# A change to a kernel

A Trainium2 kernel in raw Bass for eight cores. Each change is traced through the code before it is run; then its result is given, and at the end why.

## The inputs

The reference program's inputs, by name, type and shape, before any split over the cores:

~~~text
L0_attn_x: float32 [8, 2048, 1024]
L0_attn_Wq: float32 [1024, 1024]
L0_attn_Wk: float32 [1024, 1024]
L0_attn_Wv: float32 [1024, 1024]
L0_attn_Wo: float32 [1024, 1024]
L0_ffn_Ws1: float32 [1024, 4096]
L0_ffn_bs1: float32 [4096]
L0_ffn_Ws2: float32 [2048, 1024]
L0_ffn_bs2: float32 [1024]
L0_ffn_We1: float32 [12, 1024, 6144]
L0_ffn_be1: float32 [12, 6144]
L0_ffn_We2: float32 [12, 3072, 1024]
L0_ffn_be2: float32 [12, 1024]
L0_ffn_Wr: float32 [1024, 12]
L0_ffn_br: float32 [12]
~~~

## The kernel

This version passes the check below. Parts that the changes do not touch are left out, as marked.

~~~python
import numpy as np
import ml_dtypes
import concourse.bass as bass
import concourse.mybir as mybir
from concourse.bass_utils import run_bass_kernel_spmd
F32 = mybir.dt.float32
BF16 = mybir.dt.bfloat16
I32 = mybir.dt.int32
ALU = mybir.AluOpType
AF = mybir.ActivationFunctionType
AX = mybir.AxisListType
T = 2048
D = 1024
NT = T // 128
NF = D // 128
NQ = 4
QT = 512
E = 12
HS = 2048
HR = 3072
NSC = HS // 128
NRC = HR // 128
TAU = 1.5
EPS_LN = 1e-5
EPS_AT = 1e-12
B = 256
NB = (2 * T + E * (B - 1)) // B
NCH = NRC + NRC // 2
FAR = 1.0e6
PLACE = [28, 29, 30, 24, 25, 26, 27] + list(range(8, 24)) + list(range(8)) + list(range(31, 36))
CF_EPS = 0
CF_EAT = 1
CF_PID = 2
CF_DESC = 3
CF_THR = CF_DESC + E
NTHR = T // B - 1
CF_LT = CF_THR + NTHR
CF_IOE = CF_LT + E * E
CF_BLK = CF_IOE + E
CF_BR = CF_BLK + NB
CF_BS1 = CF_BR + E
NCF = CF_BS1 + 2 * NSC
def build_program():
    nc = bass.Bass("TRN2", target_bir_lowering=False)
    x_in = nc.dram_tensor("x", [T, D], F32, kind="ExternalInput").ap()
    wat = nc.dram_tensor("wat", [4, 128, NF * D], F32, kind="ExternalInput").ap()
    ws1 = nc.dram_tensor("ws1", [NSC, 128, 2048], F32, kind="ExternalInput").ap()
    ws2 = nc.dram_tensor("ws2", [NSC // 2, 128, 2048], F32, kind="ExternalInput").ap()
    we = nc.dram_tensor("we", [E * NCH * 128, 2048], F32, kind="ExternalInput").ap()
    be1 = nc.dram_tensor("be1", [E * 128, 2 * NRC], F32, kind="ExternalInput").ap()
    be2 = nc.dram_tensor("be2", [E, D], F32, kind="ExternalInput").ap()
    wr = nc.dram_tensor("wr", [128, NF * E], F32, kind="ExternalInput").ap()
    cf_in = nc.dram_tensor("cf", [128, NCF], F32, kind="ExternalInput").ap()
    bs2_in = nc.dram_tensor("bs2", [128, D], F32, kind="ExternalInput").ap()
    cb_in = nc.dram_tensor("cb", [128, 7 * 128], BF16, kind="ExternalInput").ap()
    out = nc.dram_tensor("out", [T, D], F32, kind="ExternalOutput").ap()
    x1d = nc.dram_tensor("x1d", [T, D], F32, kind="Internal").ap()
    xn2d = nc.dram_tensor("xn2d", [T, D], BF16, kind="Internal").ap()
    yshd = nc.dram_tensor("yshd", [T, D], F32, kind="Internal").ap()
    xg = nc.dram_tensor("xg", [NB * B, D], BF16, kind="Internal").ap()
    yg = nc.dram_tensor("yg", [NB * B, D], F32, kind="Internal").ap()
    stack = []
    def enter(cm):
        h = cm.__enter__()
        stack.append(cm)
        return h
    def sb(name, cols, dtype):
        return enter(nc.sbuf_tensor("t_" + name, [128, cols], dtype))
    def release(mark):
        while len(stack) > mark:
            stack.pop().__exit__(None, None, None)
    def sem(name):
        return enter(nc.semaphore(name))
    bank = [enter(nc.psum_tensor(f"b{i}", [128, 512], F32)) for i in range(8)]
    bank16 = [b.ap().bitcast(BF16) for b in bank]
    s_const = sem("s_const")
    s_ones = sem("s_ones")
    s_zero = sem("s_zero")
    s_xgz = sem("s_xgz")
    s_wr = sem("s_wr")
    s_wat = [sem(f"s_wat{i}") for i in range(4)]
    s_x = [sem(f"s_xi{i}") for i in range(2)]
    s_lst = sem("s_lst")
    s_lag = sem("s_lag")
    s_lsd = sem("s_lsd")
    s_lrs = sem("s_lrs")
    s_xn = sem("s_xn")
    s_ttr = sem("s_ttr")
    s_tev = sem("s_tev")
    s_pj = sem("s_pj")
    s_exp = sem("s_exp")
    s_min = sem("s_min")
    s_elu = sem("s_elu")
    s_pv = sem("s_pv")
    s_vev = sem("s_vev")
    s_sc = sem("s_sc")
    s_scev = sem("s_scev")
    s_nd = sem("s_nd")
    s_rc = sem("s_rc")
    s_dv = sem("s_dv")
    s_sb = sem("s_sb")
    s_po = sem("s_po")
    s_yev = sem("s_yev")
    s_t = sem("s_t")
    s_x1 = sem("s_x1")
    s_xn2 = sem("s_xn2")
    s_x1st = sem("s_x1st")
    s_xn2st = sem("s_xn2st")
    s_rl = sem("s_rl")
    s_lg = sem("s_lg")
    s_rt = sem("s_rt")
    s_sig = sem("s_sig")
    s_pos = sem("s_pos")
    s_xs = [sem(f"s_xs{i}") for i in range(2)]
    s_scat = [sem(f"s_scat{i}") for i in range(2)]
    s_ws1 = sem("s_ws1")
    s_ws2 = sem("s_ws2")
    s_sup = sem("s_sup")
    s_sgel = sem("s_sgel")
    s_sact = sem("s_sact")
    s_sdn = sem("s_sdn")
    s_ysh = sem("s_ysh")
    s_yshst = [sem(f"s_yshst{i}") for i in range(2)]
    s_wc = [sem(f"s_wc{i}") for i in range(NCH)]
    s_bi = [sem(f"s_bi{i}") for i in range(2)]
    s_b2 = [sem(f"s_b2_{i}") for i in range(2)]
    s_xb = [sem(f"s_xb{i}") for i in range(2)]
    s_xtr = sem("s_xtr")
    s_xT = sem("s_xT")
    s_up = sem("s_up")
    s_gel = sem("s_gel")
    s_act = sem("s_act")
    s_dn = sem("s_dn")
    s_ye = sem("s_ye")
    s_yst = sem("s_yst")
    s_g = [sem(f"s_g{i}") for i in range(2)]
    s_ld = [sem(f"s_ld{i}") for i in range(2)]
    s_fa = sem("s_fa")
    s_fb = sem("s_fb")
    s_fst = sem("s_fst")
    s_fag = sem("s_fag")
    s_fsd = sem("s_fsd")
    s_frs = sem("s_frs")
    s_fn = sem("s_fn")
    s_fo = sem("s_fo")
    s_out = [sem(f"s_out{i}") for i in range(2)]
    cf = sb("cf", NCF, F32)
    bs2 = sb("bs2c", D, F32)
    cb = sb("cb", 7 * 128, BF16)
    wrb = sb("wrb", NF * E, BF16)
    lg = sb("lg", NT * E, F32)
    slot1 = sb("slot1", NT, I32)
    slot2 = sb("slot2", NT, I32)
    w1 = sb("w1", NT, F32)
    w2 = sb("w2", NT, F32)
    idxw = sb("idxw", NB, I32)
    idxb = sb("idxb", NB, I32)
    idxe = sb("idxe", NB, I32)
    st = sb("st", 48, F32)
    mv = sb("mv", 8, F32)
    sd = sb("sd", 4, F32)
    rs = sb("rs", 4, F32)
    bi = [sb(f"bi{i}", 2 * NRC, F32) for i in range(2)]
    xb0 = sb("xb0", 2 * D, BF16)
    xT0 = sb("xT0", NF * B, BF16)
    idb, ones, upper, mask4 = cb[:, 0:128], cb[:, 128:256], cb[:, 256:384], cb[:, 384:896]
    top = len(stack)
    xn2T = sb("xn2T", NF * T, BF16)
    low = len(stack)
    watt = sb("watt", 4 * NF * D, BF16)
    xq = [sb(f"xq{i}", 4 * D, F32) for i in range(2)]
    xnb = sb("xnb", 4 * D, BF16)
    xn2b = sb("xn2b", 4 * D, BF16)
    xnT = sb("xnT", NF * QT, BF16)
    qk = sb("qk", 2 * NF * QT, BF16)
    vA = sb("vA", 4 * 16 * 65, BF16)
    ktok = sb("ktok", D, BF16)
    scT = sb("scT", 4 * 512, BF16)
    att = sb("att", D, BF16)
    Sf = sb("Sf", 8 * 65, F32)
    Sb = sb("Sb", 8 * 65, BF16)
    eb = sb("eb", 2 * 512, BF16)
    rcp = sb("rcp", 16, F32)
    ysb = qk.ap().bitcast(F32)
    attnT = xnT
    release(low)
    ws1b = sb("ws1b", NSC * 2048, BF16)
    xs = [sb(f"xs{i}", 4 * D, BF16) for i in range(2)]
    sb("hole", 3 * 2048, BF16)
    ws2b = sb("ws2b", NSC * D, BF16)
    sact = sb("sact", NSC * 512, BF16)
    sga = sb("sga", 2 * 512, F32)
    ysh = sb("ysh", 2 * D, F32)
    ra = sb("ra", NT * E, F32)
    rb = sb("rb", NT * E, F32)
    oh1 = sb("oh1", NT * E, F32)
    oh2 = sb("oh2", NT * E, F32)
    mb = sb("mb", NT * E, BF16)
    rm = sb("rm", 4 * NT, F32)
    rn = sb("rn", NB * E, F32)
    ro = sb("ro", 4 * E, F32)
    rp = sb("rp", 4 * NB, F32)
    release(top)
    wexp = sb("wexp", NCH * 2048, BF16)
    xb = [xb0, sb("xb1", 2 * D, BF16)]
    xT = [xT0, sb("xT1", NF * B, BF16)]
    act = sb("act", NRC * B, BF16)
    ga = sb("ga", 3 * B, F32)
    yb = sb("yb", 2 * D, F32)
    b2 = [sb(f"b2_{i}", D, F32) for i in range(2)]
    release(top)
    g1 = [sb(f"g1_{i}", D, F32) for i in range(2)]
    g2 = [sb(f"g2_{i}", D, F32) for i in range(2)]
    fy = [sb(f"fy{i}", D, F32) for i in range(2)]
    fx = [sb(f"fx{i}", D, F32) for i in range(2)]
    def head(g, h):
        return 4 * (g // 2) + h, g % 2
    def head_rows(hh):
        return slice(64 * hh, 64 * hh + 64)
    def tensor_program(t):
        t.wait_ge(s_const, 48)
        def transpose8(bk, src, count):
            for j in range(8):
                i = t.transpose(bank16[bk][:, j * 128:(j + 1) * 128], src(j), idb)
            i.then_inc(count, 1)
        for q in range(NQ):
            for i in range(4):
                k = 16 * q + i
                t.wait_ge(s_xn, 4 * q + i + 1)
                if k >= 2:
                    t.wait_ge(s_tev, k - 1)
                transpose8(2 + k % 2, lambda j: xnb[:, i * D + j * 128:i * D + (j + 1) * 128], s_ttr)
            t.wait_ge(s_tev, 16 * q + 4)
            for u in range(16):
                m, f = u // 8, u % 8
                if f == 0:
                    t.wait_ge(s_wat[m], 64)
                if u >= 2:
                    t.wait_ge(s_elu, 16 * q + u - 1)
                elif q > 0:
                    t.wait_ge(s_yev, 8 * q - 1 + u)
                for j in range(NF):
                    c0 = m * 8192 + j * D + f * 128
                    i = t.matmul(bank[u % 2][:, :], watt[:, c0:c0 + 128], xnT[:, j * QT:(j + 1) * QT],
                                 start=(j == 0), stop=(j == NF - 1))
                i.then_inc(s_pj, 1)
            t.wait_ge(s_wat[2], 64)
            for g in range(8):
                i4, h = g // 2, g % 2
                if g >= 2:
                    t.wait_ge(s_vev, 8 * q + g - 1)
                else:
                    t.wait_ge(s_elu, 16 * q + 15 + g)
                for j in range(NF):
# ... lines 255 to 315 left out
            for g in range(8):
                i4, h = g // 2, g % 2
                if g >= 2:
                    t.wait_ge(s_yev, 8 * q + g - 1)
                else:
                    t.wait_ge(s_vev, 8 * q + 7 + g)
                for j in range(NF):
# ... lines 323 to 341 left out
        def prefix_counts():
            t.wait_ge(s_rt, 14)
            t.matmul(bank[6][:, 0:NT * E], upper, mb[:, :], start=True, stop=False)
            for j in range(NT - 1):
                m = NT - 1 - j
                t.matmul(bank[6][:, (j + 1) * E:NT * E].rearrange("p (a b) -> p a b", a=m), ones,
                         mb[:, j * E:(j + 1) * E].unsqueeze(1).to_broadcast([128, m, E]),
                         start=False, stop=(j == NT - 2))
            for j in range(NT):
                i = t.matmul(bank[7][:, 0:E], ones, mb[:, j * E:(j + 1) * E], start=(j == 0), stop=(j == NT - 1))
            i.then_inc(s_pos, 1)
        for q in range(NQ):
            for sc in range(NSC):
                u = NSC * q + sc
                if q == 0:
                    t.wait_ge(s_ws1, 16 * NSC)
                if u >= 2:
                    t.wait_ge(s_sact, u - 1)
                for ag in range(2):
                    for j in range(NF):
                        c0 = sc * 2048 + ag * 1024 + j * 128
                        i = t.matmul(bank[2 * (u % 2) + ag][:, :], ws1b[:, c0:c0 + 128],
                                     xn2T[:, j * T + q * QT:j * T + (q + 1) * QT],
                                     start=(j == 0), stop=(j == NF - 1))
                i.then_inc(s_sup, 1)
                if u == 3:
                    prefix_counts()
            t.wait_ge(s_sact, NSC * (q + 1))
            t.wait_ge(s_ws2, 16 * NSC // 2)
            for g in range(8):
                i4, h = g // 2, g % 2
                if 8 * q + g >= 2:
                    t.wait_ge(s_ysh, 8 * q + g - 1)
                for sc in range(NSC):
                    i = t.matmul(bank[4 + g % 2][:, :], sact[:, sc * 512 + i4 * 128:sc * 512 + (i4 + 1) * 128],
                                 ws2b[:, sc * D + h * 512:sc * D + h * 512 + 512],
                                 start=(sc == 0), stop=(sc == NSC - 1))
                i.then_inc(s_sdn, 1)
        def gather_T(s, tt):
            k = 2 * s + tt
            if tt == 0:
                t.wait_ge(s_xb[s % 2], 16 * (s // 2 + 1))
            if k > 0:
                t.wait_ge(s_xT, k)
            transpose8(3, lambda j: xb[s % 2][:, tt * D + j * 128:tt * D + (j + 1) * 128], s_xtr)
        gather_T(0, 0)
        gather_T(0, 1)
        for s in range(NB):
# ... lines 390 to 406 left out
            if s > 0:
                t.wait_ge(s_ye, 4 * s)
            else:
                t.wait_ge(s_ysh, 8 * NQ)
            for sc in range(NRC):
                if sc % 2 == 0:
# ... lines 413 to 421 left out
    def scalar_program(a):
        a.wait_ge(s_const, 48)
        eps = cf[:, CF_EPS:CF_EPS + 1]
        def tev(k, dst):
            a.wait_ge(s_ttr, k + 1)
            a.activation(dst, bank16[2 + k % 2].rearrange("p (j c) -> p j c", j=8), AF.Copy).then_inc(s_tev, 1)
        def ln_sqrt(k):
            a.wait_ge(s_lag, k + 1)
            a.activation(sd[:, :], mv.ap().rearrange("p (i two) -> p i two", two=2)[:, :, 1], AF.Sqrt,
                         bias=eps).then_inc(s_lsd, 1)
        xnT_v = xnT.ap().rearrange("p (j c) -> p j c", j=8)
        xn2T_v = xn2T.ap().rearrange("p (j c) -> p j c", j=8)
        for q in range(NQ):
            ln_sqrt(3 * q)
            for i in range(4):
# ... lines 437 to 446 left out
            for c in range(4):
# ... lines 448 to 450 left out
                a.activation(xnT_v[:, :, c * 128:(c + 1) * 128],
                             bank16[2 + (k + 1) % 2].rearrange("p (j c) -> p j c", j=8), AF.Identity,
                             bias=cf[:, CF_EAT:CF_EAT + 1]).then_inc(s_tev, 1)
            for g in range(8):
                i4, h = g // 2, g % 2
# ... lines 456 to 466 left out
        a.activation(w1[:, :], rm[:, 2 * NT:3 * NT], AF.Sigmoid, scale=1.0 / TAU).then_inc(s_sig, 1)
        for u in range(NQ * NSC):
            sc = u % NSC
            a.wait_ge(s_sup, u + 1)
            a.activation(sga[:, (u % 2) * 512:(u % 2) * 512 + 512], bank[2 * (u % 2) + 1][:, :], AF.Gelu,
                         bias=cf[:, CF_BS1 + NSC + sc:CF_BS1 + NSC + sc + 1]).then_inc(s_sgel, 1)
        def xT_ev(s, tt):
            k = 2 * s + tt
            a.wait_ge(s_xtr, k + 1)
            a.activation(xT[s % 2].ap().rearrange("p (j c) -> p j c", j=8)[:, :, tt * 128:(tt + 1) * 128],
                         bank16[3].rearrange("p (j c) -> p j c", j=8), AF.Copy).then_inc(s_xT, 1)
        xT_ev(0, 0)
        xT_ev(0, 1)
        a.wait_ge(s_sdn, 8 * NQ)
        a.wait_ge(s_yshst[0], 8 * NT)
        a.wait_ge(s_yshst[1], 8 * NT)
# ... lines 483 to 499 left out
    def vector_program(v):
        v.wait_ge(s_const, 48)
        v.memset(vA[:, :], 1.0).then_inc(s_ones, 1)
        def ln(k, src):
            for i in range(4):
                for h in range(2):
                    z = v.bn_stats(st[:, (2 * i + h) * 6:(2 * i + h) * 6 + 6], src(i)[:, h * 512:h * 512 + 512])
            z.then_inc(s_lst, 1)
            v.wait_ge(s_lst, k + 1)
            for i in range(4):
                z = v.bn_aggr(mv[:, 2 * i:2 * i + 2], st[:, 12 * i:12 * i + 12])
            z.then_inc(s_lag, 1)
            v.wait_ge(s_lsd, k + 1)
            v.reciprocal(rs[:, :], sd[:, :]).then_inc(s_lrs, 1)
            v.wait_ge(s_lrs, k + 1)
        def tile(buf, i):
            return buf[:, i * D:(i + 1) * D]
        for q in range(NQ):
            x = xq[q % 2]
            v.wait_ge(s_x[q % 2], 16 * (q // 2 + 1))
# ... lines 520 to 522 left out
            for i in range(4):
                v.tensor_scalar(tile(xnb, i), tile(x, i), mv[:, 2 * i:2 * i + 1], rs[:, i:i + 1], ALU.subtract,
                                ALU.mult).then_inc(s_xn, 1)
            for u in range(16):
                e2 = eb[:, (u % 2) * 512:(u % 2) * 512 + 512]
                v.wait_ge(s_exp, 16 * q + u + 1)
                v.tensor_scalar(e2, e2, 1.0, None, ALU.min, ALU.bypass).then_inc(s_min, 1)
                v.wait_ge(s_min, 16 * q + u + 1)
                v.scalar_tensor_tensor(qk[:, u * QT:(u + 1) * QT], bank[u % 2][:, :], 1.0, e2, ALU.add,
                                       ALU.max).then_inc(s_elu, 1)
            for c in range(4):
                n = 4 * q + c
                for g in range(4):
                    v.wait_ge(s_sc, 6 * n + g + 1)
                    v.tensor_tensor(scT[:, g * 512:(g + 1) * 512], bank[4 + g % 2][:, :], mask4,
                                    ALU.mult).then_inc(s_scev, 1)
                if n > 0:
                    v.wait_ge(s_tev, 16 * q + 4 + 2 * c if c > 0 else 16 * (q - 1) + 12)
                for g in range(4):
                    nd = bank[6 + g % 2][:, 0:260].rearrange("p (h e) -> p h e", h=4)
# ... lines 543 to 547 left out
                    v.tensor_tensor(att[:, g // 2 * 512:(g // 2 + 1) * 512].rearrange(
                        "p (h two e) -> p h two e", h=4, two=2)[:, :, g % 2, :], nd[:, :, 0:64],
                                    rcp[:, 4 * g:4 * g + 4].unsqueeze(2).to_broadcast([128, 4, 64]),
                                    ALU.mult).then_inc(s_dv, 1)
                if n < NT - 1:
                    for p in range(2):
                        v.wait_ge(s_sc, 6 * n + 5 + p)
                        sf = Sf[:, p * 260:(p + 1) * 260]
                        if n == 0:
                            v.tensor_copy(sf, bank[4 + p][:, 0:260]).then_inc(s_scev, 1)
                        else:
                            v.tensor_tensor(sf, sf, bank[4 + p][:, 0:260], ALU.add).then_inc(s_scev, 1)
                    for p in range(2):
                        v.wait_ge(s_scev, 6 * n + 5 + p)
# ... lines 562 to 564 left out
            for i in range(4):
                v.tensor_scalar(tile(ysb, i), tile(ysb, i), mv[:, 2 * i:2 * i + 1], rs[:, i:i + 1], ALU.subtract,
                                ALU.mult).then_inc(s_t, 1)
            for i in range(4):
                v.wait_ge(s_t, 4 * q + i + 1)
                v.tensor_tensor(tile(x, i), tile(x, i), tile(ysb, i), ALU.add).then_inc(s_x1, 1)
            v.wait_ge(s_x1, 4 * (q + 1))
            ln(3 * q + 2, lambda i: tile(x, i))
# ... lines 573 to 575 left out
            for i in range(4):
                v.tensor_scalar(tile(xn2b, i), tile(x, i), mv[:, 2 * i:2 * i + 1], rs[:, i:i + 1], ALU.subtract,
                                ALU.mult).then_inc(s_xn2, 1)
            for i in range(4):
                n = 4 * q + i
                v.wait_ge(s_rl, n + 1)
                v.tensor_tensor(lg[:, n * E:(n + 1) * E], bank[6 + n % 2][:, 0:E], cf[:, CF_BR:CF_BR + E],
                                ALU.add).then_inc(s_lg, 1)
        def by_tile(buf):
            return buf[:, 0:NT * E].rearrange("p (n e) -> p n e", n=NT)
        def per_tile(ap):
            return ap.unsqueeze(2).to_broadcast([128, NT, E])
        def per_expert(ap):
            return ap.unsqueeze(1).to_broadcast([128, NT, E])
        lg3, ra3, rb3, oh13, oh23 = by_tile(lg), by_tile(ra), by_tile(rb), by_tile(oh1), by_tile(oh2)
        desc = per_expert(cf[:, CF_DESC:CF_DESC + E])
        m1, m2, dd, rk = (rm[:, i * NT:(i + 1) * NT] for i in range(4))
        v.wait_ge(s_lg, NT)
        v.wait_ge(s_xn2st, 16 * NQ)
        v.wait_ge(s_x1st, 16 * NQ)
        v.wait_ge(s_tev, 16 * NQ)
        v.tensor_reduce(m1, lg3, AX.X, ALU.max).then_inc(s_rt, 1)
        v.wait_ge(s_rt, 1)
        v.tensor_tensor(ra3, lg3, per_tile(m1), ALU.is_equal).then_inc(s_rt, 1)
        v.wait_ge(s_rt, 2)
        v.tensor_tensor(rb3, ra3, desc, ALU.mult).then_inc(s_rt, 1)
        v.wait_ge(s_rt, 3)
        v.tensor_reduce(rk, rb3, AX.X, ALU.max).then_inc(s_rt, 1)
        v.wait_ge(s_rt, 4)
        v.tensor_tensor(oh13, rb3, per_tile(rk), ALU.is_equal).then_inc(s_rt, 1)
        v.wait_ge(s_rt, 5)
        v.scalar_tensor_tensor(ra[:, :], oh1[:, :], -1e30, lg[:, :], ALU.mult, ALU.add).then_inc(s_rt, 1)
        v.wait_ge(s_rt, 6)
        v.tensor_reduce(m2, ra3, AX.X, ALU.max).then_inc(s_rt, 1)
        v.wait_ge(s_rt, 7)
        v.tensor_tensor(rb3, ra3, per_tile(m2), ALU.is_equal).then_inc(s_rt, 1)
        v.wait_ge(s_rt, 8)
        v.tensor_tensor(ra3, rb3, desc, ALU.mult).then_inc(s_rt, 1)
        v.wait_ge(s_rt, 9)
        v.tensor_reduce(rk, ra3, AX.X, ALU.max).then_inc(s_rt, 1)
        v.wait_ge(s_rt, 10)
        v.tensor_tensor(oh23, ra3, per_tile(rk), ALU.is_equal).then_inc(s_rt, 1)
        v.tensor_tensor(dd, m1, m2, ALU.subtract).then_inc(s_rt, 1)
        v.wait_ge(s_rt, 12)
        v.tensor_tensor(mb[:, :], oh1[:, :], oh2[:, :], ALU.add).then_inc(s_rt, 1)
        v.wait_ge(s_sig, 1)
        v.tensor_scalar(w2[:, :], w1[:, :], -1.0, 1.0, ALU.mult, ALU.add).then_inc(s_rt, 1)
        cmp7 = rn[:, 0:E * NTHR].rearrange("p (e k) -> p e k", e=E)
        more, start = ro[:, 0:E], ro[:, E:2 * E]
        pre12 = rn[:, 0:E * E].rearrange("p (e k) -> p e k", e=E)
        cmpb = rn[:, 0:NB * E].rearrange("p (b e) -> p b e", b=NB)
        ebk, fw, same, again = (rp[:, i * NB:(i + 1) * NB] for i in range(4))
        def place_slots(part):
            if part == 0:
                v.wait_ge(s_pos, 1)
                v.tensor_tensor(cmp7, bank[7][:, 0:E].unsqueeze(2).to_broadcast([128, E, NTHR]),
                                cf[:, CF_THR:CF_THR + NTHR].unsqueeze(1).to_broadcast([128, E, NTHR]),
                                ALU.is_gt).then_inc(s_rt, 1)
                v.wait_ge(s_rt, 15)
                v.tensor_reduce(more, cmp7, AX.X, ALU.add).then_inc(s_rt, 1)
                v.wait_ge(s_rt, 16)
                v.tensor_tensor(pre12, more.unsqueeze(1).to_broadcast([128, E, E]),
                                cf[:, CF_LT:CF_LT + E * E].rearrange("p (e k) -> p e k", e=E), ALU.mult).then_inc(s_rt, 1)
                v.wait_ge(s_rt, 17)
                v.tensor_reduce(start, pre12, AX.X, ALU.add).then_inc(s_rt, 1)
            elif part == 1:
                v.wait_ge(s_rt, 18)
                v.tensor_tensor(start, start, cf[:, CF_IOE:CF_IOE + E], ALU.add).then_inc(s_rt, 1)
                v.wait_ge(s_rt, 19)
                v.scalar_tensor_tensor(ra3, per_expert(start), float(B),
                                       bank[6][:, 0:NT * E].rearrange("p (n e) -> p n e", n=NT), ALU.mult,
                                       ALU.add).then_inc(s_rt, 1)
                v.wait_ge(s_rt, 20)
                v.tensor_tensor(rb3, oh13, ra3, ALU.mult).then_inc(s_rt, 1)
                v.wait_ge(s_rt, 21)
                v.tensor_reduce(m1, rb3, AX.X, ALU.add).then_inc(s_rt, 1)
            elif part == 2:
                v.wait_ge(s_rt, 22)
                v.tensor_tensor(rb3, oh23, ra3, ALU.mult).then_inc(s_rt, 1)
                v.wait_ge(s_rt, 23)
                v.tensor_reduce(m2, rb3, AX.X, ALU.add).then_inc(s_rt, 1)
                v.wait_ge(s_rt, 24)
                v.tensor_copy(slot1[:, :], m1).then_inc(s_rt, 1)
                v.tensor_copy(slot2[:, :], m2).then_inc(s_rt, 1)
            elif part == 3:
                v.tensor_tensor(cmpb, cf[:, CF_BLK:CF_BLK + NB].unsqueeze(2).to_broadcast([128, NB, E]),
                                start.unsqueeze(1).to_broadcast([128, NB, E]), ALU.is_ge).then_inc(s_rt, 1)
                v.wait_ge(s_rt, 27)
                v.tensor_reduce(ebk, cmpb, AX.X, ALU.add).then_inc(s_rt, 1)
                v.wait_ge(s_rt, 28)
                v.tensor_scalar(idxe[:, :], ebk, -1.0, None, ALU.add, ALU.bypass).then_inc(s_rt, 1)
                v.tensor_scalar(fw, ebk, 128.0, -128.0, ALU.mult, ALU.add).then_inc(s_rt, 1)
            elif part == 4:
                v.wait_ge(s_rt, 30)
                v.tensor_scalar(idxb[:, :], fw, cf[:, CF_PID:CF_PID + 1], None, ALU.add, ALU.bypass).then_inc(s_rt, 1)
                v.tensor_scalar(same, ebk, float(NCH * 128), float(-NCH * 128), ALU.mult, ALU.add).then_inc(s_rt, 1)
                v.wait_ge(s_rt, 32)
                v.tensor_scalar(fw, same, cf[:, CF_PID:CF_PID + 1], None, ALU.add, ALU.bypass).then_inc(s_rt, 1)
                v.tensor_tensor(again[:, 1:NB], ebk[:, 1:NB], ebk[:, 0:NB - 1], ALU.is_equal).then_inc(s_rt, 1)
            elif part == 5:
                v.wait_ge(s_rt, 34)
                v.scalar_tensor_tensor(fw[:, 1:NB], again[:, 1:NB], FAR, fw[:, 1:NB], ALU.mult, ALU.add).then_inc(s_rt, 1)
                v.wait_ge(s_rt, 35)
                v.tensor_copy(idxw[:, :], fw).then_inc(s_rt, 1)
        for q in range(NQ):
            for sc in range(NSC):
                u = NSC * q + sc
                v.wait_ge(s_sgel, u + 1)
                v.scalar_tensor_tensor(sact[:, sc * 512:(sc + 1) * 512], bank[2 * (u % 2)][:, :],
                                       cf[:, CF_BS1 + sc:CF_BS1 + sc + 1], sga[:, (u % 2) * 512:(u % 2) * 512 + 512],
                                       ALU.add, ALU.mult).then_inc(s_sact, 1)
                if 4 <= u < 10:
                    place_slots(u - 4)
            for g in range(8):
                i4, h = g // 2, g % 2
                n = 4 * q + i4
                c0 = (n % 2) * D + h * 512
                v.wait_ge(s_sdn, 8 * q + g + 1)
                if n >= 2:
                    v.wait_ge(s_yshst[n % 2], 16 * (n // 2))
                v.tensor_tensor(ysh[:, c0:c0 + 512], bank[4 + g % 2][:, :], bs2[:, h * 512:h * 512 + 512],
                                ALU.add).then_inc(s_ysh, 1)
        v.wait_ge(s_yshst[0], 8 * NT)
        v.wait_ge(s_yshst[1], 8 * NT)
        for s in range(NB):
            for c in range(NRC):
                u = NRC * s + c
                v.wait_ge(s_gel, u + 1)
                v.scalar_tensor_tensor(act[:, c * B:(c + 1) * B], bank[u % 3][:, 0:B], bi[s % 2][:, c:c + 1],
                                       ga[:, (u % 3) * B:(u % 3 + 1) * B], ALU.add, ALU.mult).then_inc(s_act, 1)
            v.wait_ge(s_dn, 12 * (s + 1))
            v.wait_ge(s_b2[s % 2], 16 * (s // 2 + 1))
            if s > 0:
                v.wait_ge(s_yst, 16 * s)
            for tt in range(2):
                for h in range(2):
                    v.tensor_tensor(yb[:, tt * D + h * 512:tt * D + h * 512 + 512], bank[4 + 2 * tt + h][:, :],
                                    b2[s % 2][:, h * 512:h * 512 + 512], ALU.add).then_inc(s_ye, 1)
        for n in range(NT):
            i = n % 2
            y = fy[i][:, :]
            v.wait_ge(s_ld[i], 32 * (n // 2 + 1))
            v.wait_ge(s_g[i], 32 * (n // 2 + 1))
            v.scalar_tensor_tensor(y, g1[i][:, :], w1[:, n:n + 1], y, ALU.mult, ALU.add).then_inc(s_fa, 1)
            v.wait_ge(s_fa, n + 1)
            v.scalar_tensor_tensor(y, g2[i][:, :], w2[:, n:n + 1], y, ALU.mult, ALU.add).then_inc(s_fb, 1)
            v.wait_ge(s_fb, n + 1)
            v.bn_stats(st[:, 12 * i:12 * i + 6], fy[i][:, 0:512])
            v.bn_stats(st[:, 12 * i + 6:12 * i + 12], fy[i][:, 512:1024]).then_inc(s_fst, 1)
            v.wait_ge(s_fst, n + 1)
            v.bn_aggr(mv[:, 2 * i:2 * i + 2], st[:, 12 * i:12 * i + 12]).then_inc(s_fag, 1)
            v.wait_ge(s_fsd, n + 1)
            v.reciprocal(rs[:, i:i + 1], sd[:, i:i + 1]).then_inc(s_frs, 1)
            v.wait_ge(s_frs, n + 1)
            v.tensor_scalar(y, y, mv[:, 2 * i:2 * i + 1], rs[:, i:i + 1], ALU.subtract, ALU.mult).then_inc(s_fn, 1)
            v.wait_ge(s_fn, n + 1)
            v.tensor_tensor(y, y, fx[i][:, :], ALU.add).then_inc(s_fo, 1)
    def gpsimd_program(g):
        def cast(dst, src, count):
            g.dma_start(dst, src).then_inc(count, 16)
        for m in range(4):
            for k in range(4):
                cast(watt[:, m * 8192 + k * 2048:m * 8192 + (k + 1) * 2048], wat[m, :, k * 2048:(k + 1) * 2048], s_wat[m])
            if m == 0:
                cast(wrb[:, :], wr[:, :], s_wr)
        for sc in range(NSC):
            if sc == 0:
                g.wait_ge(s_pj, 16 * NQ - 8)
            elif sc == 4:
                g.wait_ge(s_pj, 16 * NQ)
            elif sc == 8:
                g.wait_ge(s_pv, 8 * NQ)
            elif sc == 12:
                g.wait_ge(s_po, 8 * NQ)
            cast(ws1b[:, sc * 2048:(sc + 1) * 2048], ws1[sc], s_ws1)
        g.wait_ge(s_x1st, 16 * NQ)
        g.wait_ge(s_xn2st, 16 * NQ)
        g.wait_ge(s_ttr, 16 * NQ)
        for k in range(NSC // 2):
            cast(ws2b[:, k * 2048:(k + 1) * 2048], ws2[k], s_ws2)
        g.wait_ge(s_rt, 36)
        g.wait_ge(s_xgz, 16 * NB)
        for q in range(NQ):
            g.wait_ge(s_xs[q % 2], 16 * (q // 2 + 1))
            for i in range(4):
                n = 4 * q + i
                for slot in (slot1, slot2):
                    g.indirect_dma_start(
                        out=xg, out_offset=bass.IndirectOffsetOnAxis(ap=slot[:, n:n + 1], axis=0),
                        in_=xs[q % 2][:, i * D:(i + 1) * D], in_offset=None).then_inc(s_scat[q % 2], 16)
        def bias_up(s):
            g.indirect_dma_start(out=bi[s % 2][:, :], out_offset=None, in_=be1,
                                 in_offset=bass.IndirectOffsetOnAxis(ap=idxb[:, s:s + 1], axis=0)).then_inc(s_bi[s % 2], 16)
        def bias_down(s):
            g.indirect_dma_start(out=b2[s % 2][:, :], out_offset=None, in_=be2,
                                 in_offset=bass.IndirectOffsetOnAxis(ap=idxe[:, s:s + 1], axis=0)).then_inc(s_b2[s % 2], 16)
        last_row = g.alloc_register("last_row")
        g.reg_mov(last_row, E * NCH * 128 - 1)
        bias_up(0)
        for s in range(NB):
            for c in range(NCH):
                if s == 0:
                    if c == 3:
                        g.wait_ge(s_scat[0], 16 * 16)
                        g.wait_ge(s_scat[1], 16 * 16)
                    elif 7 <= c <= 23:
                        g.wait_ge(s_sup, NSC * (NQ - 1) + min(c - 6, NSC))
                    elif c == 31:
                        g.wait_ge(s_sdn, 8 * NQ)
                elif c < NRC:
                    g.wait_ge(s_up, NRC * (s - 1) + c + 1)
                else:
                    g.wait_ge(s_dn, 12 * (s - 1) + c - NRC + 1)
                g.indirect_dma_start(out=wexp[:, PLACE[c] * 2048:(PLACE[c] + 1) * 2048], out_offset=None, in_=we,
                                     in_offset=bass.IndirectOffsetOnAxis(ap=idxw[:, s:s + 1], axis=0),
                                     element_offset=c * 128 * 2048, bounds_check=last_row,
                                     oob_is_err=False).then_inc(s_wc[c], 16)
            if s == 0:
                g.wait_ge(s_yshst[0], 8 * NT)
                g.wait_ge(s_yshst[1], 8 * NT)
                bias_down(0)
            if s + 1 < NB:
                if s > 0:
                    g.wait_ge(s_ye, 4 * s)
                bias_up(s + 1)
                bias_down(s + 1)
        g.wait_ge(s_yst, 16 * NB)
        for n in range(NT):
            i = n % 2
            if n >= 2:
                g.wait_ge(s_fb, n - 1)
            for slot, dst in ((slot1, g1), (slot2, g2)):
                g.indirect_dma_start(out=dst[i][:, :], out_offset=None, in_=yg,
                                     in_offset=bass.IndirectOffsetOnAxis(ap=slot[:, n:n + 1], axis=0)).then_inc(s_g[i], 16)
    def sync_program(s):
        s.dma_start(cf[:, :], cf_in[:, :]).then_inc(s_const, 16)
        s.dma_start(cb[:, :], cb_in[:, :]).then_inc(s_const, 16)
        s.dma_start(bs2[:, :], bs2_in[:, :]).then_inc(s_const, 16)
        def quarter(dram, q):
            return dram[q * QT:(q + 1) * QT, :].rearrange("(i p) d -> p i d", p=128)
        def tiles(buf):
            return buf.ap().rearrange("p (i d) -> p i d", i=4)
        for q in range(2):
            s.dma_start(tiles(xq[q]), quarter(x_in, q)).then_inc(s_x[q], 16)
        s.wait_ge(s_zero, 1)
        for b in range(NB):
            s.dma_start(xg[b * B:(b + 1) * B, :].rearrange("(p i) d -> p (i d)", p=128),
                        xn2T[:, 0:2 * D]).then_inc(s_xgz, 16)
        for q in range(NQ):
            s.wait_ge(s_x1, 4 * (q + 1))
            s.dma_start(quarter(x1d, q), tiles(xq[q % 2])).then_inc(s_x1st, 16)
            s.wait_ge(s_xn2, 4 * (q + 1))
            s.dma_start(quarter(xn2d, q), tiles(xn2b)).then_inc(s_xn2st, 16)
            if q + 2 < NQ:
                s.wait_ge(s_x1st, 16 * (q + 1))
                s.dma_start(tiles(xq[q % 2]), quarter(x_in, q + 2)).then_inc(s_x[q % 2], 16)
        s.wait_ge(s_xn2st, 16 * NQ)
        s.wait_ge(s_tev, 16 * NQ)
        s.wait_ge(s_x1st, 16 * NQ)
        for q in range(2):
            s.dma_start(tiles(xs[q]), quarter(xn2d, q)).then_inc(s_xs[q], 16)
        for q in range(2, NQ):
            s.wait_ge(s_scat[q % 2], 128)
            s.dma_start(tiles(xs[q % 2]), quarter(xn2d, q)).then_inc(s_xs[q % 2], 16)
        for n in range(NT):
            if n == 8:
                s.wait_ge(s_scat[0], 256)
                s.wait_ge(s_scat[1], 256)
                s.dma_start(xb[0].ap().rearrange("p (i d) -> p i d", i=2),
                            xg[0:B, :].rearrange("(i p) d -> p i d", p=128)).then_inc(s_xb[0], 16)
            s.wait_ge(s_ysh, 2 * n + 2)
            s.dma_start(yshd[n * 128:(n + 1) * 128, :], ysh[:, (n % 2) * D:(n % 2 + 1) * D]).then_inc(s_yshst[n % 2], 16)
        def block_rows(dram, b):
            return dram[b * B:(b + 1) * B, :].rearrange("(i p) d -> p i d", p=128)
        s.wait_ge(s_yshst[0], 8 * NT)
        s.wait_ge(s_yshst[1], 8 * NT)
        s.dma_start(xb[1].ap().rearrange("p (i d) -> p i d", i=2), block_rows(xg, 1)).then_inc(s_xb[1], 16)
        for b in range(NB):
            if b + 2 < NB:
                s.wait_ge(s_xtr, 2 * (b + 1))
                s.dma_start(xb[b % 2].ap().rearrange("p (i d) -> p i d", i=2),
                            block_rows(xg, b + 2)).then_inc(s_xb[b % 2], 16)
            s.wait_ge(s_ye, 4 * (b + 1))
            s.dma_start(block_rows(yg, b), yb.ap().rearrange("p (i d) -> p i d", i=2)).then_inc(s_yst, 16)
        s.wait_ge(s_yst, 16 * NB)
        for n in range(NT + 2):
            i = n % 2
            if n >= 2:
                m = n - 2
                s.wait_ge(s_fo, m + 1)
                s.dma_start(out[m * 128:(m + 1) * 128, :], fy[i][:, :]).then_inc(s_out[i], 16)
            if n < NT:
                if n >= 2:
                    s.wait_ge(s_out[i], 16 * (n // 2))
                s.dma_start(fy[i][:, :], yshd[n * 128:(n + 1) * 128, :]).then_inc(s_ld[i], 16)
                s.dma_start(fx[i][:, :], x1d[n * 128:(n + 1) * 128, :]).then_inc(s_ld[i], 16)
        s.wait_ge(s_out[0], 16 * NT // 2)
        s.wait_ge(s_out[1], 16 * NT // 2)
    blk = nc.Block()
    block = blk.__enter__()
    @block.tensor
    def _(t):
        tensor_program(t)
    @block.vector
    def _(v):
        vector_program(v)
    @block.scalar
    def _(a):
        scalar_program(a)
    @block.gpsimd
    def _(g):
        g.memset(xn2T[:, 0:2 * D], 0.0).then_inc(s_zero, 1)
        gpsimd_program(g)
    @block.sync
    def _(s):
        sync_program(s)
    blk.__exit__(None, None, None)
    release(0)
    return nc
_CACHED = {}
def _consts(bs1, br):
    cf = np.zeros((128, NCF), dtype=np.float32)
    cf[:, CF_EPS] = EPS_LN
    cf[:, CF_EAT] = EPS_AT
    cf[:, CF_PID] = np.arange(128)
    cf[:, CF_DESC:CF_DESC + E] = np.arange(E, 0, -1)
    cf[:, CF_THR:CF_THR + NTHR] = B * np.arange(1, NTHR + 1)
    cf[:, CF_LT:CF_LT + E * E] = np.tril(np.ones((E, E)), -1).reshape(-1)
    cf[:, CF_IOE:CF_IOE + E] = np.arange(E)
    cf[:, CF_BLK:CF_BLK + NB] = np.arange(NB)
    cf[:, CF_BR:CF_BR + E] = br
    cf[:, CF_BS1:CF_BS1 + 2 * NSC] = bs1.reshape(2 * NSC, 128).T
    return cf
def _bf16_consts():
    cb = np.zeros((128, 7 * 128), dtype=np.float32)
    cb[:, 0:128] = np.eye(128)
    cb[:, 128:256] = 1.0
    cb[:, 256:384] = np.triu(np.ones((128, 128)), 1)
    for i in range(4):
        cb[:, 384 + i * 128:384 + (i + 1) * 128] = np.triu(np.ones((128, 128)))
    return cb.astype(ml_dtypes.bfloat16)
def _by_rows(w):
    k, n = w.shape
    return np.ascontiguousarray(w.reshape(k // 128, 128, n).transpose(1, 0, 2).reshape(128, -1))
def _gated(w, n):
    return w.reshape(NF, 128, 2, n, 128).transpose(3, 1, 2, 0, 4).reshape(n, 128, 2048)
def _down(w, n):
    return w.reshape(n // 2, 2, 128, D).transpose(0, 2, 1, 3).reshape(n // 2, 128, 2048)
def kernel(L0_attn_x, L0_attn_Wq, L0_attn_Wk, L0_attn_Wv, L0_attn_Wo,
# ... lines 925 to 937 left out
    shared = {
        "wat": np.stack([_by_rows(np.asarray(w, np.float32).T)
                         for w in (L0_attn_Wq, L0_attn_Wk, L0_attn_Wv, L0_attn_Wo)]),
        "ws1": np.ascontiguousarray(_gated(np.asarray(L0_ffn_Ws1, np.float32), NSC)),
        "ws2": np.ascontiguousarray(_down(np.asarray(L0_ffn_Ws2, np.float32), NSC)),
        "we": we.reshape(E * NCH * 128, 2048),
        "be1": np.ascontiguousarray(be1.reshape(E, 2 * NRC, 128).transpose(0, 2, 1).reshape(E * 128, 2 * NRC)),
        "be2": np.ascontiguousarray(np.asarray(L0_ffn_be2, np.float32)),
        "wr": _by_rows(np.asarray(L0_ffn_Wr, np.float32)),
        "cf": _consts(np.asarray(L0_ffn_bs1, np.float32), np.asarray(L0_ffn_br, np.float32)),
        "bs2": np.ascontiguousarray(np.broadcast_to(np.asarray(L0_ffn_bs2, np.float32)[None, :], (128, D))),
        "cb": _bf16_consts(),
    }
# ... lines 951 to 958 left out
~~~

## The check

Each version is built for the chip and then run in the instruction-level simulator with its race detector on. The run must end, and the outputs must be finite and agree with the reference within bounds. A version can fail by a data race, a semaphore race, a deadlock, NaN or inf, wrong values, a read of memory that it has not written, or a refusal by the build. The simulator fills memory that was never written with NaN and refuses most reads of bytes that still belong to an earlier tile.

## Change 1, to the kernel above

~~~diff
--- before.py
+++ after.py
@@ -110,6 +110,7 @@
     s_lg = sem("s_lg")
     s_rt = sem("s_rt")
     s_sig = sem("s_sig")
+    s_sp = sem("s_sp")
     s_pos = sem("s_pos")
     s_xs = [sem(f"s_xs{i}") for i in range(2)]
     s_scat = [sem(f"s_scat{i}") for i in range(2)]
@@ -198,7 +199,7 @@
     mb = sb("mb", NT * E, BF16)
     rm = sb("rm", 4 * NT, F32)
     rn = sb("rn", NB * E, F32)
-    ro = sb("ro", 4 * E, F32)
+    ro = sb("ro", 4 * E + 1, F32)
     rp = sb("rp", 4 * NB, F32)
     release(top)
     wexp = sb("wexp", NCH * 2048, BF16)
@@ -621,7 +622,9 @@
         v.wait_ge(s_sig, 1)
         v.tensor_scalar(w2[:, :], w1[:, :], -1.0, 1.0, ALU.mult, ALU.add).then_inc(s_rt, 1)
         cmp7 = rn[:, 0:E * NTHR].rearrange("p (e k) -> p e k", e=E)
-        more, start = ro[:, 0:E], ro[:, E:2 * E]
+        more, start, lone, extra = (ro[:, i * E:(i + 1) * E] for i in range(4))
+        used = ro[:, 4 * E:4 * E + 1]
+        lower = cf[:, CF_LT:CF_LT + E * E].rearrange("p (e k) -> p e k", e=E)
         pre12 = rn[:, 0:E * E].rearrange("p (e k) -> p e k", e=E)
         cmpb = rn[:, 0:NB * E].rearrange("p (b e) -> p b e", b=NB)
         ebk, fw, same, again = (rp[:, i * NB:(i + 1) * NB] for i in range(4))
@@ -634,11 +637,24 @@
                 v.wait_ge(s_rt, 15)
                 v.tensor_reduce(more, cmp7, AX.X, ALU.add).then_inc(s_rt, 1)
                 v.wait_ge(s_rt, 16)
-                v.tensor_tensor(pre12, more.unsqueeze(1).to_broadcast([128, E, E]),
-                                cf[:, CF_LT:CF_LT + E * E].rearrange("p (e k) -> p e k", e=E), ALU.mult).then_inc(s_rt, 1)
+                v.tensor_scalar(lone, more, 0.0, None, ALU.is_equal, ALU.bypass).then_inc(s_sp, 1)
+                v.tensor_reduce(used, more, AX.X, ALU.add).then_inc(s_sp, 1)
+                v.wait_ge(s_sp, 2)
+                v.tensor_tensor(pre12, lone.unsqueeze(1).to_broadcast([128, E, E]), lower, ALU.mult).then_inc(s_sp, 1)
+                v.wait_ge(s_sp, 3)
+                v.tensor_reduce(start, pre12, AX.X, ALU.add).then_inc(s_sp, 1)
+                v.wait_ge(s_sp, 4)
+                v.tensor_scalar(extra, start, used, float(NB - E), ALU.add, ALU.is_lt).then_inc(s_sp, 1)
+                v.wait_ge(s_sp, 5)
+                v.tensor_tensor(extra, extra, lone, ALU.mult).then_inc(s_sp, 1)
+            elif part == 1:
+                v.wait_ge(s_sp, 6)
+                v.tensor_tensor(more, more, extra, ALU.add).then_inc(s_sp, 1)
+                v.wait_ge(s_sp, 7)
+                v.tensor_tensor(pre12, more.unsqueeze(1).to_broadcast([128, E, E]), lower, ALU.mult).then_inc(s_rt, 1)
                 v.wait_ge(s_rt, 17)
                 v.tensor_reduce(start, pre12, AX.X, ALU.add).then_inc(s_rt, 1)
-            elif part == 1:
+            elif part == 2:
                 v.wait_ge(s_rt, 18)
                 v.tensor_tensor(start, start, cf[:, CF_IOE:CF_IOE + E], ALU.add).then_inc(s_rt, 1)
                 v.wait_ge(s_rt, 19)
@@ -649,7 +665,7 @@
                 v.tensor_tensor(rb3, oh13, ra3, ALU.mult).then_inc(s_rt, 1)
                 v.wait_ge(s_rt, 21)
                 v.tensor_reduce(m1, rb3, AX.X, ALU.add).then_inc(s_rt, 1)
-            elif part == 2:
+            elif part == 3:
                 v.wait_ge(s_rt, 22)
                 v.tensor_tensor(rb3, oh23, ra3, ALU.mult).then_inc(s_rt, 1)
                 v.wait_ge(s_rt, 23)
@@ -657,7 +673,7 @@
                 v.wait_ge(s_rt, 24)
                 v.tensor_copy(slot1[:, :], m1).then_inc(s_rt, 1)
                 v.tensor_copy(slot2[:, :], m2).then_inc(s_rt, 1)
-            elif part == 3:
+            elif part == 4:
                 v.tensor_tensor(cmpb, cf[:, CF_BLK:CF_BLK + NB].unsqueeze(2).to_broadcast([128, NB, E]),
                                 start.unsqueeze(1).to_broadcast([128, NB, E]), ALU.is_ge).then_inc(s_rt, 1)
                 v.wait_ge(s_rt, 27)
@@ -665,14 +681,14 @@
                 v.wait_ge(s_rt, 28)
                 v.tensor_scalar(idxe[:, :], ebk, -1.0, None, ALU.add, ALU.bypass).then_inc(s_rt, 1)
                 v.tensor_scalar(fw, ebk, 128.0, -128.0, ALU.mult, ALU.add).then_inc(s_rt, 1)
-            elif part == 4:
+            elif part == 5:
                 v.wait_ge(s_rt, 30)
                 v.tensor_scalar(idxb[:, :], fw, cf[:, CF_PID:CF_PID + 1], None, ALU.add, ALU.bypass).then_inc(s_rt, 1)
                 v.tensor_scalar(same, ebk, float(NCH * 128), float(-NCH * 128), ALU.mult, ALU.add).then_inc(s_rt, 1)
                 v.wait_ge(s_rt, 32)
                 v.tensor_scalar(fw, same, cf[:, CF_PID:CF_PID + 1], None, ALU.add, ALU.bypass).then_inc(s_rt, 1)
                 v.tensor_tensor(again[:, 1:NB], ebk[:, 1:NB], ebk[:, 0:NB - 1], ALU.is_equal).then_inc(s_rt, 1)
-            elif part == 5:
+            elif part == 6:
                 v.wait_ge(s_rt, 34)
                 v.scalar_tensor_tensor(fw[:, 1:NB], again[:, 1:NB], FAR, fw[:, 1:NB], ALU.mult, ALU.add).then_inc(s_rt, 1)
                 v.wait_ge(s_rt, 35)
@@ -684,7 +700,7 @@
                 v.scalar_tensor_tensor(sact[:, sc * 512:(sc + 1) * 512], bank[2 * (u % 2)][:, :],
                                        cf[:, CF_BS1 + sc:CF_BS1 + sc + 1], sga[:, (u % 2) * 512:(u % 2) * 512 + 512],
                                        ALU.add, ALU.mult).then_inc(s_sact, 1)
-                if 4 <= u < 10:
+                if 4 <= u < 11:
                     place_slots(u - 4)
             for g in range(8):
                 i4, h = g // 2, g % 2
@@ -759,6 +775,7 @@
             g.wait_ge(s_xs[q % 2], 16 * (q // 2 + 1))
             for i in range(4):
                 n = 4 * q + i
+                g.wait_ge(s_sup, min(12 + 2 * n, NSC) if n < 3 else NSC + 2 * (n - 2))
                 for slot in (slot1, slot2):
                     g.indirect_dma_start(
                         out=xg, out_offset=bass.IndirectOffsetOnAxis(ap=slot[:, n:n + 1], axis=0),
~~~

### Trace

1. The diff, hunk by hunk.
 - `s_sp = sem("s_sp")`: one new semaphore.
 - `ro` grows from 48 to 49 F32 columns, so `rp` may move by a few bytes.
 - `more, start, lone, extra` become the four 12-column slices of `ro`, `used` is column 48, and `lower` names the CF_LT table.
 - Part 0 now computes `lone`, `used`, a first `pre12`, a first `start`, and `extra` twice, counted on `s_sp` 1 to 6.
 - A new part 1 adds `extra` into `more` (`s_sp` 7), then does the old `pre12` and `start` (`s_rt` 17, 18).
 - Old parts 1 to 5 become 2 to 6, and the guard becomes `4 <= u < 11`.
 - GpSimd: each token tile n of the scatter loop gains a wait on `s_sup`.

2. Space. NCF = 249, NB = 27. Permanent buffers: 996 + 4096 + 1792 + 192 + 768 + 128 + 128 + 324 + 256 + 384 + 4096 + 4096 = 17256 bytes. `xn2T` 32768 gives 50024. Second phase: `ws1b` 65536, `xs` 16384, hole 12288, `ws2b` 32768, `sact` 16384, `sga` 4096, `ysh` 8192 reach 205672. Then `ra`..`oh2` 3072, `mb` 384, `rm` 256, `rn` 1296, `ro` 196, `rp` 432 reach 211308. The Trainium skill's SBUF page gives about 208 KiB usable, 212992 bytes. Even with every tensor rounded up to 32 bytes the sum is about 211.5 thousand, so it fits.

3. Does the moved `rp` or longer `ro` touch live bytes? In the first phase those offsets hold the end of `eb` and `rcp` (`eb` spans about 208920 to 210968). Both are last used in attention on q = 3, before `s_lg` reaches NT, which Vector waits for at the head of the routing. Expert buffers end at `b2`, about 204648, below `ro`. No new overlap matters.

4. The Vector chain. Is each read behind its writer's completion? `lone` and `used` follow `wait_ge(s_rt, 16)`, which covers `more`. `pre12` follows `s_sp` 2; it overwrites `cmp7`, whose reader finished at `s_rt` 16. `start` follows 3, `extra` follows 4, with `used` complete at 2. The in-place multiply follows 5. In part 1 `more` is rewritten after 6, its readers having finished at 2; `pre12` is rewritten after 7, its earlier reader having finished at 4. The second `start` follows `s_rt` 17 and the reader of the first `start` finished at 5. Seven increments come in order from one engine, and no wait exceeds them. The chain is ordered.

5. Operands. `v.tensor_scalar(extra, start, used, float(NB - E), ALU.add, ALU.is_lt)` takes a [128, 1] F32 pointer and an immediate. The Trainium skill's Vector page allows either form of scalar, and both are fp32. All operands lie in SBUF at partition 0.

6. Values. `more` is the block count minus one for a nonempty expert. An expert with `more` = 0 gets one extra block while (lone experts before it) + `used` < 15. Thus the total stays at most 12 + 15 = 27 = NB. An extra block holds zero rows of `xg`, whose result no slot names, and `again` marks it as a repeat so its weights stay. Slots and block starts use the same `start`, so the meaning holds.

7. `s_rt` total. 14 before, then `cmp7` 15, `more` 16, `pre12` 17, `start` 18: as before, so the later constants up to 36 hold. At u = 10, part 6 is reached in quarter 0, before the down projections. GpSimd's `g.wait_ge(s_rt, 36)` is satisfiable without any scatter.

8. The new GpSimd wait: `g.wait_ge(s_sup, min(12 + 2 * n, NSC) if n < 3 else NSC + 2 * (n - 2))`. NSC = 16. n = 0 gives 12, n = 1 gives 14, n = 2 gives 16, n = 3 gives 18, n = 7 gives 26, n = 15 gives 42. Tensor increments `s_sup` 64 times in all, so the totals are reachable. The question is whether Tensor can pass 16 while the scatters wait.

9. Tensor's side. After u = 15, `s_sup` is 16. Before u = 16 it must issue the eight down groups of q = 0, each with `if 8 * q + g >= 2: t.wait_ge(s_ysh, 8 * q + g - 1)`. So g = 5 needs `s_ysh` 4, g = 6 needs 5, g = 7 needs 6.

10. Vector's side. After `sact` for u = 0..15 it evacuates g = 0..3 (n = 0, 1) with no store wait, bringing `s_ysh` to 4. At g = 4, n = 2: `v.wait_ge(s_yshst[n % 2], 16 * (n // 2))` is `s_yshst[0]` >= 16. That increment comes from the store of `ysh` tile 0 on Sync.

11. Sync's side. Before its loop over `yshd` stores, the program has `for q in range(2, NQ): s.wait_ge(s_scat[q % 2], 128)`. For q = 2 this needs `s_scat[0]` >= 128, which is eight scatters of 16: tiles 0 to 3, two slots each. For q = 3 it needs `s_scat[1]` >= 128, tiles 4 to 7. Only after both does the first `yshd` store issue, since Sync runs its stream in order.

12. Closing the loop. GpSimd issues tiles 0, 1, 2 at `s_sup` 12, 14, 16: six scatters, `s_scat[0]` at most 96. Tile 3 waits for `s_sup` 18. `s_sup` 17 needs Tensor past g = 6 and g = 7, which need `s_ysh` 5 and 6. These need Vector past g = 4, which needs `s_yshst[0]` 16, which needs Sync past `s_scat[0]` 128, which needs tile 3. Is there another source? Sync's and GpSimd's programs are printed whole apart from nothing relevant here: `s_yshst` is incremented only by the store, `s_scat` only by the scatters. Scalar's up-loop only feeds `s_sgel` and cannot advance `s_sup`. The left-out Tensor lines do not belong to the printed shared loop.

13. Did the earlier version avoid it? There the scatters waited only on `s_rt`, `s_xgz` and `s_xs`; all sixteen of quarters 0 and 1 could complete with `s_sup` at 16 or less, so Sync went on to its stores. The new wait for n = 3 adds the edge that completes the cycle. Even if tile 3 were free, tile 4 would ask for 20 and leave `s_scat[1]` short.

14. Weighing. The block arithmetic, its ordering and the space close. The scatter wait makes a four-way cycle, GpSimd on Tensor, Tensor on Vector, Vector on Sync, Sync on GpSimd, with fixed semaphore counts and independent of timing. No ordering fault was found that would be met before it. The forecast is a hang in the first quarter of the shared expert, with `s_sup` at 16, `s_ysh` at 4 and `s_scat[0]` at 96.

Verdict before the run: it deadlocks (chance of passing: 2 in 100).

### Result

The version deadlocked.

~~~text
DeadlockException: Deadlock detected!
simulate(): machine quiescent with 5 timeline(s) still parked — deadlock:
  Core 0: PE waits for DVE, DVE waits for SP, SP waits for PL, PL waits for PE.
  Core 0: PE is stuck at I-3698 (EventSemaphore, just before kernel.py:377): s_ysh (Sem153) is 4 and must be >= 5. DVE I-22041 (TensorTensor, kernel.py:712) would add 1, but comes 1 instruction after I-22040, where DVE is stuck; 27 more instructions would add to it.
  Core 0: DVE is stuck at I-22040 (EventSemaphore, just before kernel.py:712): s_yshst0 (Sem154) is 0 and must be >= 16. SP I-28959 (DMACopy, kernel.py:864) would add 16, but comes 5 instructions after I-28954, where SP is stuck; 7 more instructions would add to it.
  Core 0: SP is stuck at I-28954 (EventSemaphore, just before kernel.py:856): s_scat0 (Sem145) is 96 and must be >= 128. PL I-26685 (DMACopy, kernel.py:780) would add 16, but comes 2 instructions after I-26683, where PL is stuck; 9 more instructions would add to it.
  Core 0: PL is stuck at I-26683 (EventSemaphore, just before kernel.py:780): s_sup (Sem149) is 16 and must be >= 18. PE I-3748 (Matmult, kernel.py:364) would add 1, but comes 50 instructions after I-3698, where PE is stuck; 47 more instructions would add to it.
  Core 0: ACT is stuck at I-24407 (EventSemaphore, just before kernel.py:472): s_sup (Sem149) is 16 and must be >= 17. PE I-3748 (Matmult, kernel.py:364) would add 1, but comes 50 instructions after I-3698, where PE is stuck; 47 more instructions would add to it.
~~~

## Trying a fix

Step 12 of the trace found this cycle: PE lacks s_ysh 5, DVE s_yshst0 16, SP s_scat0 128, PL s_sup 18. Tiles 0 to 7 must ask for at most 16; step 13 already warns of tile 4. Later tiles may follow their stores' progress.

~~~diff
--- before.py
+++ after.py
@@ -776,5 +776,5 @@
             for i in range(4):
                 n = 4 * q + i
-                g.wait_ge(s_sup, min(12 + 2 * n, NSC) if n < 3 else NSC + 2 * (n - 2))
+                g.wait_ge(s_sup, min(12 + 2 * n, NSC) if n < 8 else NSC + 2 * (n - 2))
                 for slot in (slot1, slot2):
                     g.indirect_dma_start(
~~~

Tiles 0 to 7 now need s_sup 16 at most, reached before any down group, so Sync passes both 128 waits. Tiles 8 to 15 need 28 to 42. Sync's wait for 256 comes at n = 8, after eight stores; these let Tensor reach 48, so no second cycle closes. No space or count changes. The remaining risk is a value or operand fault in the block arithmetic, which had run only in part. Chance of passing: 91 in 100.

The patched version passed the check.

The pass confirms the cure: with Sync's loops as printed, each wait is reachable. Tiles 3 to 7 lose their staggering, all waiting for 16. "must ask for at most 16" is too strong, since Sync's reload waits could instead move among its stores. "which had run only in part" is false: GpSimd had passed `g.wait_ge(s_rt, 36)`, so the whole block arithmetic had run. The patched version was not run on a chip.

## Why change 1 failed

Each engine runs its stream in order, and a wait holds everything behind it, as the message shows. A scatter that a reload needs may therefore wait only for progress that no store behind that reload has to allow. In the first kernel the scatters had no `s_sup` wait, so they completed without any store to `yshd`.

The counts do not depend on timing, so a chip would hang too (not run).

The trace in hindsight. Steps 8 to 12 decided it, and the message bears out their counts. The byte total 211308, the block bound 27 and the wait values 26 and 42 recount correctly. The patched version keeps the new routing arithmetic and its `s_sp` chain, so its pass supports steps 2 to 7 as far as the check reaches. Step 3's claim that `eb` and `rcp` are last used in attention rests partly on left-out lines. The runs showed no second fault.

To carry over. When a wait on another engine's progress is added to one engine's loop, follow what that progress needs through every other in-order stream, counting each semaphore at every trip that waits, to see whether anything on the way needs work held behind the new wait.
